# A change to a kernel

A Trainium2 kernel in raw Bass. Each change is traced through the code before it is run; then its result is given, and at the end why.

## The inputs

From the reference program:

~~~python
kernel_name = 'mk_xattn_ffn_d4_seqx_r8_ec0af7'
~~~

The reference program's inputs, by name, type and shape:

~~~text
x: float32 [2, 512, 128]
ctx_1024: float32 [2, 77, 128]
mask_BxS2_bk0: bool [2, 77]
mask_1xSxS2_ff0: float32 [1, 512, 77]
L0_xattn_W_Q: float32 [128, 128]
L0_xattn_b_Q: float32 [128]
L0_xattn_W_K: float32 [128, 128]
L0_xattn_b_K: float32 [128]
L0_xattn_W_V: float32 [128, 128]
L0_xattn_b_V: float32 [128]
L0_xattn_W_O: float32 [128, 128]
L0_xattn_b_O: float32 [128]
L0_ffn_gate_w: float32 [8, 128]
L0_ffn_gate_b: float32 [8]
L0_ffn_w1: float32 [8, 256, 128]
L0_ffn_b1: float32 [8, 256]
L0_ffn_w3: float32 [8, 256, 128]
L0_ffn_b3: float32 [8, 256]
L0_ffn_w2: float32 [8, 128, 128]
L0_ffn_b2: float32 [8, 128]
L0_ffn_sw1: float32 [256, 128]
L0_ffn_sb1: float32 [256]
L0_ffn_sw3: float32 [256, 128]
L0_ffn_sb3: float32 [256]
L0_ffn_sw2: float32 [128, 128]
L0_ffn_sb2: float32 [128]
L1_xattn_W_v: float32 [128, 128]
L1_xattn_W_k: float32 [128, 128]
L1_xattn_W_q: float32 [128, 128]
L1_xattn_W_o: float32 [128, 128]
L1_xattn_b_o: float32 [128]
L1_ffn_ln_g: float32 [128]
L1_ffn_ln_b: float32 [128]
L1_ffn_w_qkv: float32 [3072, 128]
L1_ffn_w_lo: float32 [128, 1024]
L1_ffn_rt_q: float32 [2, 128]
L1_ffn_rt_kv: float32 [2, 128]
L1_ffn_qnorm_g: float32 [2, 128]
L1_ffn_cnorm_g: float32 [2, 128]
L1_ffn_null_kv: float32 [2, 2, 16, 1, 64]
L1_ffn_w_q: float32 [2, 1024, 128]
L1_ffn_w_kv: float32 [2, 2048, 128]
L1_ffn_w_out: float32 [2, 128, 1024]
L2_xattn_kernel_q: float32 [128, 128]
L2_xattn_bias_q: float32 [128]
L2_xattn_kernel_k: float32 [128, 128]
L2_xattn_bias_k: float32 [128]
L2_xattn_kernel_v: float32 [128, 128]
L2_xattn_bias_v: float32 [128]
L2_ffn_t_emb: float32 [4, 128]
L2_ffn_sw1: float32 [128, 256]
L2_ffn_sb1: float32 [256]
L2_ffn_sw3: float32 [128, 256]
L2_ffn_sb3: float32 [256]
L2_ffn_sw2: float32 [256, 128]
L2_ffn_sb2: float32 [128]
L2_ffn_w1: float32 [8, 128, 128]
L2_ffn_b1: float32 [8, 128]
L2_ffn_w2: float32 [8, 128, 128]
L2_ffn_b2: float32 [8, 128]
L3_xattn_W: float32 [128, 256]
L3_xattn_b: float32 [128]
L3_ffn_w_router: float32 [128, 8]
L3_ffn_w1: float32 [8, 128, 512]
L3_ffn_b1: float32 [8, 512]
L3_ffn_w2: float32 [8, 512, 128]
L3_ffn_b2: float32 [8, 128]
~~~

## The kernel

This version passes the check below. Parts that the changes do not touch are left out, as marked.

~~~python
import math
from contextlib import ExitStack
import numpy as np
import concourse.bass as bass
from concourse import mybir
ALU = mybir.AluOpType
ACT = mybir.ActivationFunctionType
AX = mybir.AxisListType
F32 = mybir.dt.float32
BF16 = mybir.dt.bfloat16
U8 = mybir.dt.uint8
D = 128
B, S = 2, 512
T = B * S
NK = 77
H = 16
DH = 8
E = 8
W = 64
NW = S // W
NR = NW - 1
G = 2
NQ, NKV = 32, 128
NCTX = S - W
PAIRS = H // 2
IN1 = 1024
DH1 = 64
F3 = 512
LN_EPS = 1e-5
FAR = -float(2 ** 100)
NCH = 10
HK = H * NK
STAGES = 8
UP_BANKS, UP_AHEAD = 6, 8
LEAST_NORMAL = float(np.finfo(np.float32).tiny)
SMALL_LOADS = 16 * 3
L1F_LOADS = 16 * 3
L0_COLS = {"WQ": 128, "WK": 128, "WV": 128, "WO": 128, "gate": 8, "w1": 2048, "w3": 2048, "w2": 1024,
           "sw1": 256, "sw3": 256, "sw2": 128}
L1X_COLS = {"WQ": 128, "WK": 128, "WV": 128, "WO": 128}
L1F_COLS = {"q": IN1, "qr": IN1, "k": IN1, "kr": IN1, "v": IN1, "lo": IN1,
            "gq": G * IN1, "gk": G * IN1, "gv": G * IN1, "gout": G * IN1}
L2_COLS = {"WQ": 128, "WK": 128, "WV": 128, "sw1": 256, "sw3": 256, "sw2": 256,
           "W1": 128, "W2": 128, "router": 8}
HASH_COLS = {"w1": 1024, "w2": 1024}
L3_COLS = {"w1": E * F3, "w2": E * F3}
CONST_COLS = {"ident": 128, "mean": 128, "center": 128, "ctx": B * NK, "headmask": H, "tri": E * E,
              "gb0": E, "spread": NCH * 128, "blocks": NCH * (D + H), "rope": 2 * S, "band": 128,
              "lmask": 4 * NK, "cdneg": NCTX, "iota": 128}
BIAS_NAMES = (["bQ", "bK", "bV", "bO", "sb2_0"] + [f"b1_{i}" for i in range(18)] + [f"b3_{i}" for i in range(18)]
              + ["bo1", "lng", "lnb", "qg0", "qg1", "cg0", "cg1", "bq2", "bk2", "bv2"]
              + ["sb1_0", "sb1_1", "sb3_0", "sb3_1", "sb2"] + [f"hb1_{e}" for e in range(E)]
              + [f"hba_{c}" for c in range(8)] + [f"hbb_{c}" for c in range(8)] + ["b3x"]
              + [f"gb1_{i}" for i in range(4 * E)]
              + [f"nk_{i}" for i in range(G * PAIRS)] + [f"nv_{i}" for i in range(G * PAIRS)])
def offsets(cols):
    out, at = {}, 0
    for name, n in cols.items():
        out[name] = (at, n)
        at += n
    return out, at
L0_AT, L0_N = offsets(L0_COLS)
L1X_AT, L1X_N = offsets(L1X_COLS)
L1F_AT, L1F_N = offsets(L1F_COLS)
L2_AT, L2_N = offsets(L2_COLS)
HASH_AT, HASH_N = offsets(HASH_COLS)
L3_AT, L3_N = offsets(L3_COLS)
C_AT, C_N = offsets(CONST_COLS)
BIAS_AT = {n: i for i, n in enumerate(BIAS_NAMES)}
HEADS_OF_BANK = [(0, 6), (6, 12), (12, 16)]
LOCAL_UNITS = PAIRS
QUADS = H // 4
UNITS = PAIRS + G * B * QUADS
def routed(u):
    r = u - LOCAL_UNITS
    return r // (B * QUADS), r // QUADS % B, r % QUADS, r
def unit_steps(u):
    if u < LOCAL_UNITS:
        return [(u, b, w) for b in range(B) for w in range(NW)]
    return [(u, routed(u)[1], w) for w in range(NR)]
STEPS = [s for u in range(UNITS) for s in unit_steps(u)]
def step_keys(u, w):
    return W if w == 0 else 2 * W
KEYS_B = W + (NR - 1) * NKV
def keys_at(w):
    return 0 if w == 0 else W + (w - 1) * NKV
GATHERS = [(b, w, g) for g in range(G) for b in range(B) for w in range(2, NR)]
K1 = NKV + 1
ROUTED_Q = 2 * NR * 128
ROUTED_K = 2 * NR * K1
ROUTED_V = NR * 256
ROUTED_N = ROUTED_Q + ROUTED_K + ROUTED_V
ARENA = 13604
CD_ITERS = 20
CD_EPS = [max(4.0 * 0.7 ** i, 0.03) for i in range(CD_ITERS)]
CD_LAST = max(4.0 * 0.7 ** CD_ITERS, 0.03)
CD_ROWS = B * NR * G
CD_Q = 32
CD_P = CD_Q + CD_ROWS
LOGK_KV = math.log(min(NKV * 9.0 / 8.0, float(NCTX)))
LOGK_Q = math.log(min(NQ * 9.0 / 8.0, float(W)))
TOPK_ROUNDS = NKV // 8
Q_ROUNDS = NQ // 8
def cd_row(b, w, g):
    return (b * NR + w) * G + g
UNIT_FIRST, UNIT_END = {}, {}
for _i, (_u, _b, _w) in enumerate(STEPS):
    UNIT_FIRST.setdefault(_u, _i)
    UNIT_END[_u] = _i + 1
CD_ITEMS = CD_ITERS + TOPK_ROUNDS + 2
START_PIECES = [0, 1, 2, 3, 8, 9]
START_LATER = {4: 0, 5: 1, 6: 2, 7: 3, 10: 4, 11: 5}
ROPE_PIECES, LOCAL_PIECES = 8, 12
QS = S // 2
PIECES_AT = [4, 5, 6, 7, 8, 9, 10, 11, 12, 13, 14, 15]
GATHERS_AT = [5, 6, 7, 8, 9]
LATER_GATHERS_AT = [1, 4]
FIRST_ROUTED_AT = [10, 11, 11, 12, 12, 13, 14, 14, 15]
ROUTED_PIECES_AT = [0, 1, 2, 2, 3, 4, 5, 5, 6]
CIB_AT = [1, 3]
TURN_LAG, VALUE_LAG, OUT_LAG = 4, 6, 8
CD_PITCH = 2.75
CLEARS_AT = [20, UNIT_FIRST[LOCAL_UNITS - 1] + 6, UNIT_FIRST[LOCAL_UNITS - 1] + 7, UNIT_FIRST[LOCAL_UNITS] + 5]
def l1f_schedule():
    out = [(kind, 0, piece) for piece in START_PIECES for kind in ("proj", "read")]
    cd, taking = list(range(CD_ITEMS)), []
    gathered = hot = 0
    n = len(STEPS)
    def pair(kind, i):
        return [(kind, j) for j in (i, i + 1) if 0 <= j < n]
    def works(i):
        nonlocal gathered, hot
        items = []
        if i >= n:
            return items
        u, b, w = STEPS[i]
        k = i - UNIT_FIRST[u]
        pieces_at = PIECES_AT if u + 1 < LOCAL_UNITS else FIRST_ROUTED_AT if u + 1 == LOCAL_UNITS else ROUTED_PIECES_AT
        gather_at = ()
        if u >= LOCAL_UNITS and routed(u)[2] < QUADS - 1 and gathered < len(GATHERS_AT) * (routed(u)[3] // QUADS + 2):
            gather_at = LATER_GATHERS_AT
        if u == LOCAL_UNITS - 1:
            assert not cd
            gather_at = GATHERS_AT
            items += [(name,) for name, at in (("chosen", 0), ("turn_q", 2), ("gather_q", 4)) if at == k]
        if (u >= LOCAL_UNITS or u == LOCAL_UNITS - 1 and k >= 2) and hot < min(gathered + 2, len(GATHERS)):
            items.append(("onehot", hot))
            hot += 1
        if k in gather_at and gathered < len(GATHERS):
            items.append(("gather", gathered))
            gathered += 1
        if u == 0:
            items += [(kind, 0, p) for p, at in START_LATER.items() if at == k for kind in ("proj", "read")]
        if u + 1 < UNITS:
            for p, at in enumerate(pieces_at):
                if at == k:
                    items += [("proj", u + 1, p), ("read", u + 1, p)]
        if u == UNITS - 1:
            items += [("cib", c) for c, at in enumerate(CIB_AT) if at == k]
        if taking:
            items.append(("cd_take", taking.pop()))
        if cd and i >= 4 + CD_PITCH * (CD_ITEMS - len(cd)):
            items.append(("cd", cd.pop(0)))
            if CD_ITERS < items[-1][1] <= CD_ITERS + TOPK_ROUNDS:
                taking.append(items[-1][1])
        items += [("clear", c) for c, at in enumerate(CLEARS_AT) if at == i]
        return items
    for i in range(0, n + OUT_LAG + 2, 2):
        if i == n + OUT_LAG:
            out.append(("total", 0))
        out += pair("score", i)
        out += pair("turn", i - TURN_LAG)
        out += works(i)
        out += pair("sum", i)
        out += pair("value", i - VALUE_LAG)
        out += [("out", STEPS[j][0]) for j in (i - OUT_LAG, i - OUT_LAG + 1)
                if 0 <= j < n and j + 1 == UNIT_END[STEPS[j][0]]]
        out += works(i + 1)
    assert gathered == hot == len(GATHERS)
    return out
SCHEDULE = l1f_schedule()
PIECES = [(x[1], x[2]) if x[0] == "proj" else (x[1], x[0]) for x in SCHEDULE
          if x[0] in ("proj", "gather", "cib") or x[0] == "out" and x[1] >= LOCAL_UNITS]
PROJ_NO = {x: i for i, x in enumerate(PIECES)}
PROJECTED = [x for x in PIECES if x[1] not in ("out", "gather", "cib")]
def reader(u, piece):
    if piece == "out":
        return "result"
    if piece == "gather":
        return "scalar"
    if piece == "cib":
        return "scalar"
    return "vector" if (piece < ROPE_PIECES if u < LOCAL_UNITS else piece >= 5) else "scalar"
READ_OUT = [(reader(*x), sum(reader(*p) == reader(*x) for p in PIECES[:i + 1])) for i, x in enumerate(PIECES)]
def projected_no(u, piece):
    return PROJECTED.index((u, piece)) + 1
def build(nc, dram, out, stop=STAGES):
    ctx = ExitStack()
    with ctx:
        def sb(name, shape, dt=F32):
            return ctx.enter_context(nc.sbuf_tensor(name, shape, dt))
        def sem(name):
            return ctx.enter_context(nc.semaphore(name))
        ps = ctx.enter_context(nc.psum_tensor("ps", [128, 8, 512], F32))
        const = sb("const", [128, C_N])
        bias = sb("bias", [128, len(BIAS_NAMES)])
        rows = sb("rows", [E, 256])
        null_v = sb("null_v", [128, G * IN1])
        routing = sb("routing", [128, 4 * CD_ROWS + G])
        padmask = sb("padmask", [128, B * NK], U8)
        shared_w = sb("shared_w", [128, 8192])
        w_1x = sb("w_1x", [128, L1X_N])
        w_1f = sb("w_1f", [128, L1F_N])
        w_2 = sb("w_2", [128, L2_N])
        xT = sb("xT", [128, T])
        z = sb("z", [128, T])
        y = sb("y", [128, T])
        ln = sb("ln", [128, 3 * T])
        sq, rstd = ln[:, T:2 * T], ln[:, 2 * T:3 * T]
        arena = sb("arena", [128, ARENA])
        small = sb("small", [128, 512])
        eps_c = sb("eps_c", [128, 1])
        root_c = sb("root_c", [128, 1])
        def C(name):
            a, n = C_AT[name]
            return const[:, a:a + n]
        def bcol(name):
            return bias[:, BIAS_AT[name]:BIAS_AT[name] + 1]
        def W0(name):
            a, n = L0_AT[name]
            return shared_w[:, a:a + n]
        def W1(name):
            a, n = L1X_AT[name]
            return w_1x[:, a:a + n]
        def WF(name):
            a, n = L1F_AT[name]
            return w_1f[:, a:a + n]
        def W2(name):
            a, n = L2_AT[name]
            return w_2[:, a:a + n]
        def WH(name):
            a, n = HASH_AT[name]
            return const[:, C_AT["spread"][0] + a:C_AT["spread"][0] + a + n]
        def W3(name):
            a, n = L3_AT[name]
            return shared_w[:, a:a + n]
        ident = C("ident")
        mean_w, center_w = C("mean"), C("center")
        ctxT = C("ctx")
        headmask = C("headmask")
        spread = C("spread")
        blocks = C("blocks").rearrange("p (c n) -> p c n", n=D + H)
        def half(t, b):
            return t[:, b * S:(b + 1) * S]
        class Arena:
            def __init__(self, base, size):
                self.base, self.size, self.at = base, size, 0
            def take(self, n):
                assert self.at + n <= self.size, (self.at, n)
                a = self.base[:, self.at:self.at + n]
                self.at += n
                return a
        a = Arena(arena, ARENA)
        kbd = a.take(B * HK)
        vbd = a.take(B * NCH * (D + H)).rearrange("p (j n) -> p j n", n=D + H)
        sc_sb = [a.take(HK) for _ in range(2)]
        pr_sb = [a.take(HK) for _ in range(2)]
        pt_sb = a.take(NCH * 128)
        qT = a.take(T)
        oT = a.take(T)
        a = Arena(shared_w[:, L0_N:8192], 8192 - L0_N)
        v_sb = a.take(B * D)
        o_sb = [a.take(D) for _ in range(2)]
        a = Arena(arena, ARENA)
        cw_row = [a.take(T) for _ in range(2)]
        cmp_gt, cmp_eq = cw_row[0][:, 0:E * E * 8], cw_row[0][:, E * E * 8:]
        cwT = a.take(T)
        g3 = [a.take(S) for _ in range(2)]
        l3 = [a.take(S) for _ in range(2)]
        gg = [a.take(S) for _ in range(2)]
        ll = [a.take(S) for _ in range(2)]
        sg = [a.take(S) for _ in range(2)]
        gcl = [a.take(S) for _ in range(2)]
        lg = [a.take(S) for _ in range(2)]
        act_sb = [a.take(S) for _ in range(3)]
        hw = [a.take(S) for _ in range(3)]
        a = Arena(arena, ARENA)
        lb = [a.take(ROUTED_N) for _ in range(2)]
        qbd = [t[:, 0:B * NW * 128] for t in lb]
        kk = [t[:, B * NW * 128:B * NW * 128 + B * S] for t in lb]
        vv = [t[:, B * NW * 128 + B * S:B * NW * 128 + B * S + B * 7 * 128] for t in lb]
        s_t = [w_1x[:, k * 128:(k + 1) * 128] for k in range(4)]
        p_t = [a.take(130) for _ in range(4)]
        pt_pair = [a.take(256) for _ in range(2)]
        pt_t = [pt_pair[k // 2][:, k % 2 * 128:(k % 2 + 1) * 128] for k in range(4)]
        cd = a.take(4 * NCTX)
        cd_s, cd_u, cd_e, cd_pos = (cd[:, k * NCTX:(k + 1) * NCTX] for k in range(4))
        rq = [lb[0][:, 0:ROUTED_Q], cd[:, 0:ROUTED_Q], lb[1][:, 0:ROUTED_Q]]
        rk = [lb[0][:, ROUTED_Q:ROUTED_Q + ROUTED_K], w_1f[:, 0:ROUTED_K], lb[1][:, ROUTED_Q:ROUTED_Q + ROUTED_K]]
        rv = [lb[0][:, ROUTED_Q + ROUTED_K:], w_1f[:, ROUTED_K:ROUTED_K + ROUTED_V],
              lb[1][:, ROUTED_Q + ROUTED_K:]]
        onehot = [w_1f[:, ROUTED_K + ROUTED_V + k * S:ROUTED_K + ROUTED_V + (k + 1) * S] for k in range(2)]
        assert ROUTED_K + ROUTED_V + 2 * S <= L1F_AT["lo"][0]
        a = Arena(shared_w, 8192)
        xk = [a.take(B * KEYS_B) for _ in range(G)]
        xq = [a.take(B * NR * NQ) for _ in range(G)]
        zt = a.take(T)
        onehot_q = a.take(CD_ROWS * NQ)
        back_q = a.take(B * G * NR * W)
        zr = back_q[:, 0:T]
        res = [a.take(2 * D) for _ in range(1)]
        o_u = [ln[:, T:2 * T], ln[:, 2 * T:3 * T]]
        ropes = [ln[:, 0:S], ln[:, S:2 * S]]
        a = Arena(arena, ARENA)
        k2 = a.take(B * NK)
        v2 = a.take(B * D)
        q2 = a.take(T)
        s2 = a.take(8 * NK)
        p2 = a.take(8 * NK)
        pt2 = a.take(T)
        a = Arena(arena, ARENA)
        h1s = [a.take(S) for _ in range(2)]
        h3s = [a.take(S) for _ in range(2)]
        ff = [a.take(S) for _ in range(4)]
        he = [a.take(2 * 128) for _ in range(2)]
        hh = [a.take(2 * 128) for _ in range(2)]
        sa = Arena(small, 512)
        mx = [sa.take(H) for _ in range(2)]
        rinv = [sa.take(H) for _ in range(2)]
        logits, gmax, biased, cw = sa.take(64), sa.take(8), sa.take(64), sa.take(64)
        expo, rank = sa.take(64), sa.take(64)
        cd_smax, cd_m, cd_sum, cd_ln, cd_nega, cd_c, cd_logk = (sa.take(1) for _ in range(7))
        negmax, psums, prec = sa.take(8), sa.take(8), sa.take(8)
        selcol, count, cinv = sa.take(CD_ROWS), sa.take(B * NR), sa.take(B * NR)
        mx2, sum2 = sa.take(8), sa.take(8)
        csum, part2 = sa.take(2), sa.take(2)
        bsum = sa.take(8)
        maskf = sb("maskf", [128, B * NK])
        cd_top = sb("cd_top", [CD_P, 8])
        cd_sel = sb("cd_sel", [CD_P, W])
        pos_t = sb("pos_t", [128, 4 * CD_P])
        loaded = {n: sem("ld_" + n) for n in ("const", "bias", "x", "L0", "L0x", "L1x", "L1f", "L2", "hash", "L3", "small")}
        s_xt = sem("s_xt")
        s_x = sem("s_x")
        s_center, s_sq, s_var, s_rstd, s_y = (sem(n) for n in ("s_center", "s_sq", "s_var", "s_rstd", "s_y"))
        dve_link, act_link, pool_link = sem("dve_link"), sem("act_link"), sem("pool_link")
        s_const = sem("s_const")
        s_cw = sem("s_cw")
        cw_dram = nc.dram_tensor("expert_weights", (2, E, T), F32).ap()
        s_out_t, s_out_c, s_out = sem("s_out_t"), sem("s_out_c"), sem("s_out")
        heads_events = ("kv", "read", "vsb", "vrep", "bd", "qp", "q", "score", "sub", "exp", "pt", "ptc", "pv", "o", "ot",
                        "otc", "wo")
        xs = [{k: sem(f"x{n}_{k}") for k in heads_events} for n in range(2)]
        gt = [{k: sem(f"g{i}_{k}") for k in ("lg", "sub", "exp", "cw", "tr", "cwt", "row0", "row1")} for i in range(2)]
        m0 = {k: sem(f"m0_{k}") for k in ("up", "c3", "gcl", "sig", "act", "wg", "l", "hw", "dn", "ll")}
        m3 = {k: sem(f"m3_{k}") for k in ("up", "gelu", "hw", "dn")}
        f1 = {k: sem(f"f1_{k}") for k in ("z2", "rs", "rms", "xq", "xk", "rt", "cds", "proj", "projc", "rope", "score",
                                          "max", "exp", "rec", "nrm", "turn", "ptc", "pv", "oc", "cdm", "cdx", "cdl",
                                          "selt", "selc", "cib", "zero", "acc",
                                          "projca", "nrm_r", "zr", "ztp", "zt", "smt", "smc", "ohq", "gq", "gqc", "oh", "gk", "clear",
                                          "wo", "res", "pos")}
        x2 = {k: sem(f"x2_{k}") for k in ("kv", "kc", "vc", "qp", "qc", "sc", "sub", "exp", "nrm", "pt", "ptc", "pv")}
        f2 = {k: sem(f"f2_{k}") for k in ("up", "c1", "h", "e", "ge", "he", "dn", "bs")}
        x3 = {k: sem(f"x3_{k}") for k in ("cs", "p2", "p1")}
        read_events = {"vector": f1["projc"], "scalar": f1["projca"], "result": f1["res"]}
        def read_out(n):
            engine, count = READ_OUT[n]
            return read_events[engine], count
        def scores(i):
            return ps[:, 4 + i // 2 % 2, i % 2 * 256:(i % 2 + 1) * 256]
        def expert_of(k):
            return (k // 2 - 1) % (E + 1), k % 2
        def up_bank(n):
            return 2 + n % 3 * 2
        SPREAD_CHUNKS = ((0, 4), (4, 8), (8, 10))
        SPREAD_BANKS = ((6, 7, 4), (2, 3, 5))
        class Link:
            def __init__(self, eng, s):
                self.eng, self.s, self.n = eng, s, 0
            def __call__(self, ins):
                self.n += 1
                ins.then_inc(self.s, 1)
                self.eng.wait_ge(self.s, self.n)
        def x_ready(stage):
            return 2 * stage + 2
        LN_OF = [0, 1, 2, 3, 5, 6, 7, 8]
        LN_LOCAL = 4
        RMS = 9
        def outputs_before(u, b):
            return 2 * u + b if u < LOCAL_UNITS else LOCAL_UNITS + u
# ... lines 391 to 409 left out
            def expert_rows(i, hidden_used, steps, first):
                sp.wait_ge(gt[i]["cwt"], 1)
                sp.dma_start(cw_dram[i], cwT[0:E, :]).then_inc(s_cw, 16)
                sp.wait_ge(s_cw, 16 * (i + 1))
                for e in range(E):
                    if e >= 2:
                        sp.wait_ge(hidden_used, first + steps * (e - 1))
                    sp.dma_start(cw_row[e % 2], cw_dram[i, e:e + 1, :].to_broadcast([128, T])).then_inc(gt[i][f"row{e % 2}"], 16)
# ... lines 418 to 439 left out
        def _(pe):
            def mm(o, l, r, start=True, stop=True):
                return nc.tensor.matmul(o, l, r, start=start, stop=stop, skip_group_check=True)
            def norm(n, src, ready, between=None):
                for b in range(B):
                    ready(b)
                    mm(ps[:, b, :], center_w, half(src, b)).then_inc(s_center, 1)
                if between:
                    between()
                for b in range(B):
                    pe.wait_ge(s_sq, 2 * n + b + 1)
                    mm(ps[:, 2 + b, :], mean_w, half(sq, b)).then_inc(s_var, 1)
            def ln_of(stage, between=None):
                norm(LN_OF[stage], xT, lambda b: pe.wait_ge(s_x, x_ready(stage) - 1 + b), between)
            def context(i, wt):
                pe.wait_ge(loaded[("L0x", "L1x")[i]], 16)
                mm(ps[:, 4, 0:B * NK], wt("WK"), ctxT)
                for b in range(B):
                    last = mm(ps[0:NK, 5, b * D:(b + 1) * D], ctxT[:, b * NK:(b + 1) * NK], wt("WV"))
                last.then_inc(xs[i]["kv"], 1)
            def heads(i, wt):
                x = xs[i]
                n = LN_OF[2 * i]
                def spread_values(b, k):
                    c0, c1 = SPREAD_CHUNKS[k]
                    for c in range(c0, c1):
                        m = min(128, HK - 128 * c)
                        last = mm(ps[0:m, SPREAD_BANKS[b][k], (c - c0) * 128:(c - c0 + 1) * 128],
                                  spread[0:NK, 128 * c:128 * c + m], v_sb[0:NK, b * D:(b + 1) * D])
                    last.then_inc(x["vrep"], 1)
# ... lines 470 to 478 left out
                for k in range(3):
                    spread_values(1, k)
                def score(t):
                    if t == 0:
                        pe.wait_ge(x["q"], 2)
                        pe.wait_ge(x["bd"], 7)
                    else:
                        pe.wait_ge(x["read" if i == 0 else "sub"], t)
                    for k, (h0, h1) in enumerate(HEADS_OF_BANK):
                        last = mm(ps[:, k, 0:(h1 - h0) * NK], qT[:, t * 128:(t + 1) * 128],
                                  kbd[:, (t // 4) * HK + h0 * NK:(t // 4) * HK + h1 * NK])
                    last.then_inc(x["score"], 1)
                def turn(t):
                    pe.wait_ge(x["exp"], t + 1)
                    for k, (c0, c1) in enumerate(((0, 4), (4, 8), (8, 10))):
                        if t >= 1:
                            pe.wait_ge(x["ptc"], 3 * (t - 1) + k + 1)
                        for c in range(c0, c1):
                            m = min(128, HK - 128 * c)
                            last = nc.tensor.transpose(ps[0:m, 3 + k, (c - c0) * 128:(c - c0 + 1) * 128],
                                                       pr_sb[t % 2][:, 128 * c:128 * c + m], ident)
                        last.then_inc(x["pt"], 1)
                def value(t):
                    pe.wait_ge(x["ptc"], 3 * t + 3)
                    if t >= 1:
                        pe.wait_ge(x["o"], t)
                    for c in range(NCH):
                        m = min(128, HK - 128 * c)
                        last = mm(ps[:, 6, 0:D + H], pt_sb[0:m, c * 128:(c + 1) * 128],
                                  vbd[0:m, (t // 4) * NCH + c, :], start=(c == 0), stop=(c == NCH - 1))
                    last.then_inc(x["pv"], 1)
                def back(t):
                    pe.wait_ge(x["o"], t + 1)
                    if t >= 4 and t % 4 == 0:
                        pe.wait_ge(x["otc"], t // 4)
                    nc.tensor.transpose(ps[:, 7, (t % 4) * 128:(t % 4 + 1) * 128], o_sb[t % 2], ident)\
                        .then_inc(x["ot"], 1)
                score(0)
                for t in range(8 + 1):
                    if t >= 1:
                        turn(t - 1)
                    if t + 1 < 8:
                        score(t + 1)
                    if t >= 1:
                        value(t - 1)
                    if t >= 2:
                        back(t - 2)
# ... lines 526 to 529 left out
            def gate(i, wg, n):
                g = gt[i]
                pe.wait_ge(s_y, 2 * n + 2)
                for t in range(8):
                    last = mm(ps[:, 7, t * E:(t + 1) * E], y[:, t * 128:(t + 1) * 128], wg)
                last.then_inc(g["lg"], 1)
            def gate_turn(i):
                g = gt[i]
                pe.wait_ge(g["cw"], 1)
                for t in range(8):
                    last = nc.tensor.transpose(ps[0:E, 6 + t // 4, (t % 4) * 128:(t % 4 + 1) * 128],
                                               cw[:, t * E:(t + 1) * E], ident)
                last.then_inc(g["tr"], 1)
# ... lines 543 to 545 left out
                def up(n):
                    k, odd = n // 2, n % 2
                    e, b = expert_of(k)
                    if n >= 3:
                        pe.wait_ge(m0["ll"] if (n - 3) % 2 else m0["gcl"], (n - 3) // 2 + 1)
                    w1 = W0("w1")[:, e * 256:(e + 1) * 256] if e < E else W0("sw1")
                    w3 = W0("w3")[:, e * 256:(e + 1) * 256] if e < E else W0("sw3")
                    c = slice(odd * 128, (odd + 1) * 128)
                    mm(ps[:, up_bank(n) + 1, :], w3[:, c], half(y, b)).then_inc(m0["up"], 1)
                    mm(ps[:, up_bank(n), :], w1[:, c], half(y, b)).then_inc(m0["up"], 1)
                def down(k):
                    e, b = expert_of(k)
                    pe.wait_ge(m0["hw"], k + 1)
                    w = W0("w2")[:, e * 128:(e + 1) * 128] if e < E else W0("sw2")
                    mm(ps[:, b, :], w, hw[k % 3], start=(e == E), stop=(e == E - 1)).then_inc(m0["dn"], 1)
# ... lines 561 to 574 left out
            def l1f():
# ... lines 576 to 596 left out
                def proj(u, piece):
# ... lines 598 to 639 left out
                    last.then_inc(f1["proj"], 1)
                def score(i):
                    u, b, w = STEPS[i]
                    nk = step_keys(u, w)
                    if i == 0:
# ... lines 645 to 651 left out
                    if i >= 4 and i % 2 == 0:
                        pe.wait_ge(f1["max"] if STEPS[i - 3][0] < LOCAL_UNITS else f1["exp"], i - 2)
                    o = scores(i)
                    if u < LOCAL_UNITS:
# ... lines 656 to 658 left out
                    else:
                        r = routed(u)[3] % 3
                        for j in range(2):
                            k0 = (j * NR + w) * K1
                            last = mm(o[:, 0:nk + 1], rq[r][:, (j * NR + w) * 128:(j * NR + w + 1) * 128],
                                      rk[r][:, k0:k0 + nk + 1], start=(j == 0), stop=(j == 1))
                    last.then_inc(f1["score"], 1)
                def turn(i):
                    u, b, w = STEPS[i]
                    if u < LOCAL_UNITS:
                        pe.wait_ge(f1["nrm"], i + 1)
                    else:
                        pe.wait_ge(f1["nrm_r"], i + 1 - UNIT_FIRST[LOCAL_UNITS])
                    if i >= 2 and i % 2 == 0:
                        pe.wait_ge(f1["ptc"], i // 2)
                    c0, m = (0 if u < LOCAL_UNITS else 1), step_keys(u, w)
                    nc.tensor.transpose(ps[0:m, 6, i % 2 * 128:(i % 2 + 1) * 128], p_t[i % 4][:, c0:c0 + m], ident)\
                        .then_inc(f1["turn"], 1)
                def value(i):
                    u, b, w = STEPS[i]
                    m = step_keys(u, w)
                    if i % 2 == 0:
# ... lines 681 to 726 left out
                def chosen():
                    pe.wait_ge(f1["pos"], 1)
                    pe.wait_ge(*read_out(PROJ_NO[LOCAL_UNITS - 1, LOCAL_PIECES - 1]))
                    for t in range(4):
                        m = min(128, NCTX - 128 * t)
                        last = nc.tensor.transpose(ps[0:m, 2, t * CD_P:(t + 1) * CD_P],
                                                   cd_pos[0:CD_P, 128 * t:128 * t + m], ident[0:CD_P, 0:CD_P])
                    last.then_inc(f1["selt"], 1)
                def turn_q():
                    pe.wait_ge(f1["ohq"], 1)
                    for bg in range(B * G):
                        for k, m in ((0, 4 * NQ), (1, (NR - 4) * NQ)):
                            c0 = bg * NR * NQ + k * 4 * NQ
                            last = nc.tensor.transpose(ps[0:m, 3, (bg * 2 + k) * W:(bg * 2 + k + 1) * W],
                                                       onehot_q[0:W, c0:c0 + m], ident[0:W, 0:W])
                    last.then_inc(f1["smt"], 1)
# ... lines 743 to 768 left out
                def inverse_counts(b):
                    n = PROJ_NO[b, "cib"]
                    pe.wait_ge(*read_out(n - 2))
                    for w in range(NR):
                        last = mm(ps[:, 2 + n % 2, (w + 1) * W:(w + 2) * W],
                                  cinv[0:W, b * NR + w:b * NR + w + 1].to_broadcast([W, 128]), ident[0:W, 0:W])
                    last.then_inc(f1["cib"], 1)
                for item in SCHEDULE:
                    if item[0] == "proj":
                        proj(item[1], item[2])
                    elif item[0] == "cib":
                        inverse_counts(item[1])
                    elif item[0] == "score":
                        score(item[1])
                    elif item[0] == "turn":
                        turn(item[1])
                    elif item[0] == "value":
                        value(item[1])
                    elif item[0] == "out":
                        result(item[1])
# ... lines 789 to 841 left out
                def classes(e):
                    c0 = 3 * e % 8
                    return c0, (c0 + 3) % 8
                def down(e):
                    pe.wait_ge(f2["he"], e + 1)
                    for k, c in enumerate(classes(e)):
                        for b in range(B):
                            last = mm(ps8[:, b, :, c], WH("w2")[:, e * 128:(e + 1) * 128],
                                      hh[e % 2][:, k * 128 + b * 64:k * 128 + (b + 1) * 64], start=False,
                                      stop=(e == E - 1))
                    last.then_inc(f2["dn"], 1)
# ... lines 853 to 862 left out
            def l3x():
                n = LN_OF[6]
                pe.wait_ge(x3["cs"], 1)
                mm(ps[:, 4, 0:B], W2("W2"), csum).then_inc(x3["p2"], 1)
                for b in range(B):
                    pe.wait_ge(s_y, 2 * n + b + 1)
                    mm(ps[:, b, :], W2("W1"), half(y, b)).then_inc(x3["p1"], 1)
            def l3f():
                gate(1, W2("router"), LN_OF[7])
                pe.wait_ge(loaded["L3"], 32)
                NT = F3 // 128
                n_t = 2 * E * NT
                def down(k):
                    eb, f = k // NT, k % NT
                    e, b = eb // 2, eb % 2
                    pe.wait_ge(m3["hw"], k + 1)
                    c = (e * NT + f) * 128
                    mm(ps[:, b, :], W3("w2")[:, c:c + 128], hw[k % 3], start=False,
                       stop=(e == E - 1 and f == NT - 1)).then_inc(m3["dn"], 1)
                def up(k):
                    eb, f = k // NT, k % NT
                    e, b = eb // 2, eb % 2
                    if k >= UP_BANKS:
                        pe.wait_ge(m3["gelu"], k - UP_BANKS + 1)
                    mm(ps[:, 2 + k % UP_BANKS, :], W3("w1")[:, (e * NT + f) * 128:(e * NT + f + 1) * 128], half(y, b))\
                        .then_inc(m3["up"], 1)
# ... lines 889 to 924 left out
        def _(dve):
            link = Link(dve, dve_link)
            V = nc.vector
            def norm(n, dst, between=None):
                if between:
                    between()
                for b in range(B):
                    dve.wait_ge(s_rstd, 2 * n + b + 1)
                    if n == LN_LOCAL:
                        link(V.scalar_tensor_tensor(half(dst, b), ps[:, b, :], bcol("lng"), half(rstd, b),
                                                    ALU.mult, ALU.mult))
                        V.tensor_scalar(half(dst, b), half(dst, b), bcol("lnb"), None, ALU.add).then_inc(s_y, 1)
                    else:
                        V.tensor_tensor(half(dst, b), ps[:, b, :], half(rstd, b), ALU.mult).then_inc(s_y, 1)
            def add_out(sem_, n, bank0, b_col):
                for b in range(B):
                    dve.wait_ge(sem_, n + b)
                    V.scalar_tensor_tensor(half(xT, b), ps[:, bank0 + b, :], b_col, half(xT, b), ALU.add, ALU.add)\
                        .then_inc(s_x, 1)
            def context(i):
                x = xs[i]
                dve.wait_ge(loaded["bias"], 16)
                dve.wait_ge(x["kv"], 1)
                V.tensor_copy(v_sb[0:NK, 0:B * D], ps[0:NK, 5, 0:B * D]).then_inc(x["vsb"], 1)
                for b in range(B):
                    kin = ps[:, 4, b * NK:(b + 1) * NK].unsqueeze(1).to_broadcast([128, H, NK])
                    kout = kbd[:, b * HK:(b + 1) * HK].rearrange("p (h k) -> p h k", k=NK)
                    hm = headmask.unsqueeze(2).to_broadcast([128, H, NK])
                    last = V.scalar_tensor_tensor(kout, kin, bcol("bK") if i == 0 else 0.0, hm, ALU.add, ALU.mult)
                last.then_inc(x["bd"], 1)
            def heads(i):
# ... lines 956 to 971 left out
                def soft(t):
                    dve.wait_ge(x["score"], t + 1)
                    if t >= 2:
                        dve.wait_ge(x["exp"], t - 1)
# ... lines 976 to 998 left out
                def outp(t):
                    dve.wait_ge(x["pv"], t + 1)
                    if t >= 2:
                        dve.wait_ge(x["ot"], t - 1)
                    r = rinv[t % 2]
                    link(V.reciprocal(r, ps[:, 6, D:D + H]))
                    V.tensor_tensor(o_sb[t % 2].rearrange("p (h d) -> p h d", d=DH),
                                    ps[:, 6, 0:D].rearrange("p (h d) -> p h d", d=DH),
                                    r.unsqueeze(2).to_broadcast([128, H, DH]), ALU.mult).then_inc(x["o"], 1)
# ... lines 1008 to 1016 left out
                def e3(t):
                    return t.rearrange("p (t e) -> p t e", e=E)
# ... lines 1019 to 1078 left out
            def finish(k):
                e, b = expert_of(k)
                dve.wait_ge(m0["wg"], k + 1)
                if k >= 3:
                    dve.wait_ge(m0["dn"], k - 2)
                if e < E:
                    dve.wait_ge(gt[0][f"row{e % 2}"], 16 * (e // 2 + 1))
                    V.tensor_tensor(hw[k % 3], act_sb[k % 3], half(cw_row[e % 2], b), ALU.mult).then_inc(m0["hw"], 1)
                else:
                    V.tensor_copy(hw[k % 3], act_sb[k % 3]).then_inc(m0["hw"], 1)
            def l1f():
# ... lines 1090 to 1152 left out
                def take(k):
                    link(V.match_replace(cd_e[0:CD_P, :], cd_top[:, :], cd_e[0:CD_P, :], -1.0))
                    if k - CD_ITERS == Q_ROUNDS - 1:
                        link(V.tensor_scalar(cd_sel[CD_Q:CD_P, :], cd_e[CD_Q:CD_P, 0:W], -0.5, None, ALU.is_lt))
                def rope(u, piece):
                    dve.wait_ge(f1["proj"], projected_no(u, piece))
                    r = ROPE_PIECES * u + piece
                    if r >= 2:
                        dve.wait_ge(f1["rope"], r - 1)
                    V.tensor_tensor(ropes[r % 2], ps[:, 2 + PROJ_NO[u, piece] % 2, :],
                                    C("rope")[:, piece % 2 * S:(piece % 2 + 1) * S], ALU.mult)\
                        .then_inc(f1["projc"], 1)
                def best(i):
                    u, b, w = STEPS[i]
                    nk = step_keys(u, w)
                    if i % 2 == 0:
                        dve.wait_ge(f1["score"], i + 2)
                    m = negmax[:, i % 8:i % 8 + 1]
                    if u < LOCAL_UNITS:
# ... lines 1172 to 1179 left out
                def recip(i):
                    if i % 2 == 0:
                        dve.wait_ge(f1["exp"], i + 2)
                        V.reciprocal(prec[:, i % 8:i % 8 + 2], psums[:, i % 8:i % 8 + 2]).then_inc(f1["rec"], 1)
                def turned(i):
                    if i % 2 == 1:
                        return
                    m = [step_keys(u, w) for u, b, w in STEPS[i:i + 2]]
                    dve.wait_ge(f1["turn"], i + 2)
                    if i >= 4:
# ... lines 1190 to 1196 left out
                    last.then_inc(f1["ptc"], 1)
                def values(u, piece):
                    n = PROJ_NO[u, piece]
                    g, b, quad, r = routed(u)
# ... lines 1201 to 1247 left out
                def turned_q():
                    dve.wait_ge(f1["smt"], 1)
                    dve.wait_ge(f1["clear"], 1)
                    src = ps[:, 3, :].rearrange("p (n k t) -> p n k t", k=2, t=W)
                    dst = back_q.rearrange("p (n w t) -> p n w t", w=NR, t=W)
                    for w in range(NR):
                        p = slice(w % 4 * NQ, (w % 4 + 1) * NQ)
                        last = V.tensor_copy(dst[p, :, w, :], src[p, :, w // 4, :])
                    last.then_inc(f1["smc"], 1)
                def total(b):
                    dve.wait_ge(f1["acc"], LOCAL_UNITS + B * (G - 1) + b + 1)
                    dve.wait_ge(*read_out(PROJ_NO[b, "cib"]))
                    link(V.tensor_tensor(half(ln, b)[:, W:S], half(ln, b)[:, W:S], ps[:, b, W:S], ALU.mult))
                    V.tensor_tensor(half(xT, b)[:, 0:W], half(xT, b)[:, 0:W], ps[:, b, 0:W], ALU.add)
                    V.tensor_tensor(half(xT, b)[:, W:S], half(xT, b)[:, W:S], half(ln, b)[:, W:S], ALU.add)\
                        .then_inc(s_x, 1)
                def one_hot(k):
                    b, w, g = GATHERS[k]
                    if k >= 2:
                        dve.wait_ge(f1["gk"], k - 1)
                    row = cd_row(b, w, g)
                    for t in range(w // 2 + 1):
                        m = min(128, NCTX - 128 * t)
                        last = V.tensor_scalar(onehot[k % 2][0:m, t * 128:(t + 1) * 128], C("iota")[0:m],
                                               pos_t[0:m, t * CD_P + row:t * CD_P + row + 1], None, ALU.is_equal)
                    last.then_inc(f1["oh"], 1)
                for item in SCHEDULE:
                    if item[0] == "read" and item[1] < LOCAL_UNITS and item[2] < ROPE_PIECES:
                        rope(item[1], item[2])
                    elif item[0] == "score":
                        best(item[1])
                    elif item[0] == "sum":
# ... lines 1280 to 1286 left out
                    elif item[0] == "read" and item[1] >= LOCAL_UNITS and item[2] >= 5:
                        values(item[1], item[2])
                    elif item[0] == "out" and item[1] >= LOCAL_UNITS:
                        result(item[1])
# ... lines 1291 to 1347 left out
            def l3x():
                link(V.tensor_reduce(csum, ctxT.rearrange("p (b k) -> p b k", k=NK), AX.X, ALU.add))
                V.tensor_scalar(csum, csum, 1.0 / NK, None, ALU.mult).then_inc(x3["cs"], 1)
                dve.wait_ge(x3["p2"], 1)
                link(V.tensor_scalar(part2, ps[:, 4, 0:B], bcol("b3x"), None, ALU.add))
                for b in range(B):
                    dve.wait_ge(x3["p1"], b + 1)
                    V.scalar_tensor_tensor(half(xT, b), ps[:, b, :], part2[:, b:b + 1], half(xT, b),
                                           ALU.add, ALU.add).then_inc(s_x, 1)
            def l3f():
                gate(1)
                NT = F3 // 128
# ... lines 1360 to 1384 left out
        def _(act):
            link = Link(act, act_link)
            A = nc.scalar.activation
            def logexp():
                nc.scalar.preload_act_table_set("natural_log_exp_and_others")
            def inv_root(n, b, bank, scale, bias_):
                link(A(half(rstd, b), ps[:, bank, :], ACT.Ln, bias=bias_, scale=scale))
                return A(half(rstd, b), half(rstd, b), ACT.Exp, scale=-0.5)
            def norm(n):
                for b in range(B):
                    act.wait_ge(s_center, 2 * n + b + 1)
                    A(half(sq, b), ps[:, b, :], ACT.Square).then_inc(s_sq, 1)
                for b in range(B):
                    act.wait_ge(s_var, 2 * n + b + 1)
                    inv_root(n, b, 2 + b, 1.0, eps_c[:, 0:1]).then_inc(s_rstd, 1)
# ... lines 1400 to 1408 left out
                def soft(t):
                    act.wait_ge(x["sub"], t + 1)
                    if t >= 2:
                        act.wait_ge(x["pt"], 3 * (t - 1))
                    A(pr_sb[t % 2], sc_sb[t % 2], ACT.Exp, scale=scale).then_inc(x["exp"], 1)
                def turned(t):
                    for k, (c0, c1) in enumerate(((0, 4), (4, 8), (8, 10))):
                        act.wait_ge(x["pt"], 3 * t + k + 1)
                        if t >= 1:
                            act.wait_ge(x["pv"], t)
                        if c1 < 10:
                            last = A(pt_sb[:, c0 * 128:c1 * 128], ps[:, 3 + k, :], ACT.Identity)
                        else:
                            A(pt_sb[:, 8 * 128:9 * 128], ps[:, 5, 0:128], ACT.Identity)
                            m = HK - 9 * 128
                            last = A(pt_sb[0:m, 9 * 128:10 * 128], ps[0:m, 5, 128:256], ACT.Identity)
                        last.then_inc(x["ptc"], 1)
                def back(b):
                    act.wait_ge(x["ot"], 4 * b + 4)
                    if i == 0:
                        A(half(oT, b), ps[:, 7, :], ACT.Identity, bias=bcol("bV")).then_inc(x["otc"], 1)
                    else:
                        A(half(oT, b), ps[:, 7, :], ACT.Identity).then_inc(x["otc"], 1)
# ... lines 1432 to 1439 left out
            def gate(i):
                act.wait_ge(gt[i]["sub"], 1)
                A(expo, logits, ACT.Exp).then_inc(gt[i]["exp"], 1)
# ... lines 1443 to 1459 left out
            def l1f():
# ... lines 1461 to 1503 left out
                def soft(i):
                    u, b, w = STEPS[i]
                    nk = step_keys(u, w)
                    act.wait_ge(f1["max"], i + 1 if u < LOCAL_UNITS else i // 2 * 2 + 2)
                    if i >= 4:
                        act.wait_ge(f1["turn"], i - 3)
                    if u < LOCAL_UNITS:
                        o, src, scale = p_t[i % 4][:, 0:nk], s_t[i % 4][:, 0:nk], -1.0
                    else:
                        o, src, scale = p_t[i % 4][:, 0:nk + 1], scores(i)[:, 0:nk + 1], 1.0
                    A(o, src, ACT.Exp, bias=negmax[:, i % 8:i % 8 + 1], scale=scale,
                      accum_out=psums[:, i % 8:i % 8 + 1]).then_inc(f1["exp"], 1)
                def normalise(i):
                    u, b, w = STEPS[i]
                    act.wait_ge(f1["rec"], i // 2 + 1)
                    p = p_t[i % 4][:, 0:step_keys(u, w)]
                    A(p, p, ACT.Identity, scale=prec[:, i % 8:i % 8 + 1]).then_inc(f1["nrm"], 1)
                def valued(i):
                    u, b, w = STEPS[i]
                    if w < (NW if u < LOCAL_UNITS else NR) - 1:
                        return
# ... lines 1525 to 1538 left out
                def descent(k):
                    if k < CD_ITERS:
                        if k >= 1:
                            act.wait_ge(f1["cdm"], k)
                        link(A(cd_e[0:CD_P, :], cd_u[0:CD_P, :], ACT.Exp, scale=1.0 / CD_EPS[k],
                               accum_out=cd_sum[0:CD_P, :]))
                        A(cd_ln[0:CD_P, :], cd_sum[0:CD_P, :], ACT.Ln).then_inc(f1["cdl"], 1)
                    elif k == CD_ITERS:
                        act.wait_ge(f1["cdm"], CD_ITERS)
                        A(cd_e[0:CD_P, :], cd_u[0:CD_P, :], ACT.Exp, scale=1.0 / CD_LAST).then_inc(f1["cdx"], 1)
                def gathered_q():
                    act.wait_ge(f1["gq"], 1)
                    for g in range(G):
                        for h in range(2):
                            n = (NR + h) // 2
                            src = ps[:, 2 + h, :].rearrange("p (b n g q) -> p b n g q", b=B, g=G, q=NQ)[:, :, 0:n, g, :]
                            dst = xq[g].rearrange("p (b w q) -> p b w q", b=B, q=NQ)[:, :, 1 - h:NR:2, :]
                            last = A(dst, src, ACT.Identity, scale=bcol(f"qg{g}"))
                    last.then_inc(f1["gqc"], 1)
                def gathered(k):
                    b, w, g = GATHERS[k]
                    act.wait_ge(f1["gk"], k + 1)
                    k0 = b * KEYS_B + keys_at(w)
                    A(xk[g][:, k0:k0 + NKV], ps[:, 2 + PROJ_NO[k, "gather"] % 2, 0:NKV], ACT.Identity,
                      scale=bcol(f"cg{g}")).then_inc(f1["projca"], 1)
                def inverse_counts(b):
                    n = PROJ_NO[b, "cib"]
                    act.wait_ge(f1["cib"], b + 1)
                    A(half(ln, b)[:, W:S], ps[:, 2 + n % 2, W:S], ACT.Identity).then_inc(f1["projca"], 1)
# ... lines 1568 to 1571 left out
                for item in SCHEDULE:
                    if item[0] == "cib":
                        inverse_counts(item[1])
                    elif item[0] == "read":
                        projected(item[1], item[2])
                    elif item[0] == "score":
                        soft(item[1])
                    elif item[0] == "sum" and STEPS[item[1]][0] < LOCAL_UNITS:
                        normalise(item[1])
                    elif item[0] == "value":
                        valued(item[1])
                    elif item[0] == "cd":
# ... lines 1584 to 1588 left out
            def l2x():
                for b in range(B):
                    act.wait_ge(x2["qp"], b + 1)
                    A(half(q2, b), ps[:, b, :], ACT.Identity, bias=bcol("bq2")).then_inc(x2["qc"], 1)
                for b in range(B):
                    act.wait_ge(x2["sub"], b + 1)
                    A(p2[:, b * 4 * NK:(b + 1) * 4 * NK], s2[:, b * 4 * NK:(b + 1) * 4 * NK], ACT.Exp)\
                        .then_inc(x2["exp"], 1)
# ... lines 1597 to 1610 left out
            def l3f():
                gate(1)
                nc.scalar.preload_act_table(ACT.Gelu_apprx_tanh)
                NT = F3 // 128
                for k in range(2 * E * NT):
                    e, f = k // NT // 2, k % NT
                    act.wait_ge(m3["up"], k + 1)
                    if k >= 3:
                        act.wait_ge(m3["hw"], k - 2)
                    A(act_sb[k % 3], ps[:, 2 + k % UP_BANKS, :], ACT.Gelu_apprx_tanh, bias=bcol(f"gb1_{e * NT + f}"))\
                        .then_inc(m3["gelu"], 1)
# ... lines 1622 to 1629 left out
        def _(pool):
            link = Link(pool, pool_link)
            P = nc.gpsimd
            def l0f():
                for k in range(2 * (E + 1)):
                    j = k % 2
                    pool.wait_ge(m0["l"], k + 1)
                    pool.wait_ge(m0["sig"], k + 1)
                    if k >= 3:
                        pool.wait_ge(m0["hw"], k - 2)
                    P.tensor_tensor(act_sb[k % 3], lg[j], sg[j], ALU.mult).then_inc(m0["wg"], 1)
            def l1f():
# ... lines 1642 to 1664 left out
                def normalise(i):
                    m = step_keys(STEPS[i][0], STEPS[i][2])
                    pool.wait_ge(f1["rec"], i // 2 + 1)
                    p = p_t[i % 4][:, 1:1 + m]
                    P.tensor_scalar(p, p, prec[:, i % 8:i % 8 + 1], None, ALU.mult).then_inc(f1["nrm_r"], 1)
                def clear(k):
                    if k == 0:
                        pool.wait_ge(f1["zt"], 2)
                        pool.wait_ge(f1["xk"], G * B)
                    else:
                        pool.wait_ge(*((f1["pv"], UNIT_END[LOCAL_UNITS - 2]), (f1["selt"], 1),
                                       (f1["pv"], UNIT_END[LOCAL_UNITS - 1]))[k - 1])
                    P.memset(back_q if k == 0 else rq[k - 1], 0.0).then_inc(f1["clear"], 1)
                for item in SCHEDULE:
                    if item[0] == "read" and item[1] < LOCAL_UNITS and item[2] < ROPE_PIECES:
                        rope(item[1], item[2])
                    elif item[0] == "sum" and STEPS[item[1]][0] >= LOCAL_UNITS:
                        normalise(item[1])
                    elif item[0] == "clear":
# ... lines 1684 to 1688 left out
def _layout(x):
    def pack(cols, parts, p=128):
        a = np.zeros((p, sum(cols.values())), np.float32)
        at = 0
        for name, n in cols.items():
            v = parts[name]
            a[:v.shape[0], at:at + v.shape[1]] = v
            at += n
        return a
    def tiles(w, n):
        return w.reshape(n, 128, -1).transpose(1, 0, 2).reshape(128, -1)
    def experts(w):
        return w.transpose(1, 0, 2).reshape(w.shape[1], -1)
    def glu(w):
        w = w.reshape(-1, w.shape[-2] // 2, 2, w.shape[-1])
        return w.transpose(3, 0, 2, 1).reshape(D, -1)
# ... lines 1705 to 1791 left out
def kernel(**inputs):
    import concourse.bacc as _bacc
    from concourse.bass_utils import run_bass_kernel_spmd as _run
    nc = _bacc.Bacc("TRN2", target_bir_lowering=False, num_devices=1)
    arrays = _layout(inputs)
    dram = {n: nc.dram_tensor("in_" + n, a.shape, mybir.dt.from_np(a.dtype), kind="ExternalInput").ap()
            for n, a in arrays.items()}
    out = nc.dram_tensor("out", (B, S, D), F32, kind="ExternalOutput").ap()
    build(nc, dram, out)
    r = _run(nc, [{"in_" + n: a for n, a in arrays.items()}], core_ids=[0])
    return r.results[0]["out"]
~~~

## The check

Each version is built for the chip and then run in the instruction-level simulator with its race detector on. The run must end, and the outputs must be finite and agree with the reference within bounds. A version can fail by a data race, a semaphore race, a deadlock, NaN or inf, wrong values, a read of memory that it has not written, or a refusal by the build. The simulator fills memory that was never written with NaN and refuses most reads of bytes that still belong to an earlier tile. The race detector takes semaphore waits and drains, with what follows from them, as order. Queue order serves between TensorE's matmuls and transposes, except in the row-tile case below; on another engine it does not order a compute instruction's write after an earlier compute instruction's read, whatever the distance. It also counts as data races, when nothing orders them, two engines on one PSUM bank and 32-partition quadrant, reads included; two matmuls from different row tiles of one tiling mode into one bank and quadrant; and two Pool instructions in which different Q7 cores both read or both write the same 16 partitions, the cores being counted from each operand's start partition. A wait on an engine's compute instruction covers its earlier compute instructions. Most reads of SBUF or PSUM bytes last written under another tensor's name are refused, padding included.

## Change 1, to the kernel above

~~~diff
--- before.py
+++ after.py
@@ -112,7 +112,7 @@
 START_LATER = {4: 0, 5: 1, 6: 2, 7: 3, 10: 4, 11: 5}
 ROPE_PIECES, LOCAL_PIECES = 8, 12
 QS = S // 2
-PIECES_AT = [4, 5, 6, 7, 8, 9, 10, 11, 12, 13, 14, 15]
+PIECES_AT = [1, 2, 3, 5, 6, 7, 9, 10, 11, 13, 14, 15]
 GATHERS_AT = [5, 6, 7, 8, 9]
 LATER_GATHERS_AT = [1, 4]
 FIRST_ROUTED_AT = [10, 11, 11, 12, 12, 13, 14, 14, 15]
@@ -126,6 +126,7 @@
     cd, taking = list(range(CD_ITEMS)), []
     gathered = hot = 0
     n = len(STEPS)
+    deferred = []
     def pair(kind, i):
         return [(kind, j) for j in (i, i + 1) if 0 <= j < n]
     def works(i):
@@ -168,14 +169,17 @@
     for i in range(0, n + OUT_LAG + 2, 2):
         if i == n + OUT_LAG:
             out.append(("total", 0))
-        out += pair("score", i)
+        out += pair("score", i) + deferred
         out += pair("turn", i - TURN_LAG)
         out += works(i)
         out += pair("sum", i)
-        out += pair("value", i - VALUE_LAG)
+        values = pair("value", i - VALUE_LAG)
+        later = [x for x in values[1:] if STEPS[x[1]][2] == 0]
+        out += values[:len(values) - len(later)]
         out += [("out", STEPS[j][0]) for j in (i - OUT_LAG, i - OUT_LAG + 1)
                 if 0 <= j < n and j + 1 == UNIT_END[STEPS[j][0]]]
         out += works(i + 1)
+        deferred = later
     assert gathered == hot == len(GATHERS)
     return out
 SCHEDULE = l1f_schedule()
~~~

### Trace

1. The hunks, in order.
 - `PIECES_AT` goes from steps 4..15 to `[1, 2, 3, 5, 6, 7, 9, 10, 11, 13, 14, 15]`. It places `proj`/`read` of unit u+1 for local units, and so touches PSUM banks 2 and 3 through `PROJ_NO % 2`, `ropes[r % 2]`, `lb[(u+1) % 2]`, and semaphores `proj`, `projc`, `rope`.
 - `deferred = []` is added in `l1f_schedule`.
 - The loop emits `deferred` after the score pair. The second value of a pair whose `w` is 0 moves one iteration later. This touches `value`/`valued`, and `pv`.

2. Deferred values. Local units start at multiples of 16 and `w == 0` falls at k = 0 and 8, both even, so the odd member of a local pair never has `w == 0`. Routed units start at 128, 135, 142, ...; the first odd start is 135. Pair (134, 135) is emitted at i = 140: value(134) stays, and value(135) goes after score(142), score(143) at i = 142. value(136) follows at the end of i = 142, so PE's order of values stays 134, 135, 136 and the `pv` count keeps its meaning.

3. Does the deferral create a cycle? At i = 142 turn(138) comes after value(135). PE's score(142) waits for `exp` at 140 on step 139 at most, and soft(139) waits for `turn` at 136, issued at i = 138. That is all older than value(135). On ScalarE, `valued` returns for `w` below NR-1, so value(135) adds nothing there. The last pair (238, 239) falls at i = 244, and 239 has w = 6. The loop runs to i = 248, so nothing is lost at the end. The waits inside `value` are partly left out; the printed order shows no new trouble.

4. Earlier pieces, in a middle unit, u = 3. Piece 0 of unit 4 is now issued at k = 1. It targets `lb[0]`, last used by unit 2. Unit 2's last scores precede this on PE, and its values 14, 15 come at k = 4. The Pool code that guards the destination is left out, so this rests on unseen lines. The order in unit 3 is pieces 0..11 rising, after unit 3's own pieces, all issued during unit 2.

5. Earlier pieces, first unit, u = 0. Here two lists meet. `START_PIECES` emits (0,0), (0,1), (0,2), (0,3), (0,8), (0,9). `START_LATER = {4: 0, 5: 1, 6: 2, 7: 3, 10: 4, 11: 5}` emits the rest of unit 0 at k = 0..5, and in `works` its items come before those of unit u+1. So:
 - k = 0: (0,4)
 - k = 1: (0,5), then (1,0)
 - k = 2: (0,6), then (1,1)
 - k = 3: (0,7), then (1,2)
 
 Before the change (1,0) came at k = 4, after (0,7).

6. Does any counter assume unit order? `PROJ_NO`, `READ_OUT` and `projected_no` are computed from the schedule and adapt. VectorE's `rope` does not: `r = ROPE_PIECES * u + piece`, then `if r >= 2: dve.wait_ge(f1["rope"], r - 1)`. This guards `ropes[r % 2]` and reads as one increment per rope, since r-1 increments mean ropes 0..r-2 are done. By hand: (0,0)..(0,3) are r = 0..3; (0,4) is r = 4 and waits for 3; (0,5) is r = 5 and waits for 4. Then (1,0) is r = 8 and waits for `rope` at 7.

7. Can `rope` reach 7 there? VectorE has written ropes for six pieces only: 0..5. Pool walks the same schedule through `if item[0] == "read" and item[1] < LOCAL_UNITS and item[2] < ROPE_PIECES: rope(...)`, and its body is left out. A seventh Pool rope would be for (1,0), whose product VectorE has not yet written; with one increment per piece the count stops at 6. The next pieces, (0,6) and (0,7), stand behind the blocked wait in VectorE's own stream. ScalarE's and Pool's queues are strict FIFO in the Trainium skill, and a wait likewise holds what VectorE's stream has after it.

8. What follows from the block: VectorE issues no `best` for steps 2 and 3, so `max` stops and ScalarE's soft(2) waits for it. PE comes to a halt too, at the first wait that needs VectorE's reads or copies. No engine can supply the missing increment.

9. Weighing. The deferral looks sound on the printed lines. The early destination write in step 4 is only a possibility behind unseen code. The rope count of 7 against six available is met at step 1 of unit 0 on every schedule. It depends on one increment per rope, which the slot guard and the previously rising order support. The forecast is a deadlock.

Verdict before the run: it deadlocks (chance of passing: 4 in 100).

### Result

The version deadlocked.

~~~text
DeadlockException: Deadlock detected!
simulate(): machine quiescent with 63 timeline(s) still parked — deadlock:
  core 0 I-5055: parked on SemWait { wait: SyncWait { sync_type: semaphore, id: 199, ant_name: Some("f1_rope"), wait_mode: sem_ge_imm, wait_value: Some(7), wait_reg: None }, receive_overhead_ns: 7 }
  core 0 I-7837: parked on SemWait { wait: SyncWait { sync_type: semaphore, id: 201, ant_name: Some("f1_max"), wait_mode: sem_ge_imm, wait_value: Some(3), wait_reg: None }, receive_overhead_ns: 8 }
  core 0 I-88: parked on SemWait { wait: SyncWait { sync_type: semaphore, id: 112, ant_name: Some("s_x"), wait_mode: sem_ge_imm, wait_value: Some(10), wait_reg: None }, receive_overhead_ns: 0 }
[cut]
~~~

## Trying a fix

Steps 6 and 7 found it: `f1_rope` at 7 is `rope(1, 0)` with r = 8 after six ropes; `f1_max` at 3 is `soft(2)`, as in step 8. Unit 1 must follow (0, 7); Pool's left-out `rope` likely shares the numbering, so the schedule is mended. The message is cut.

~~~diff
--- before.py
+++ after.py
@@ -137,5 +137,5 @@
         u, b, w = STEPS[i]
         k = i - UNIT_FIRST[u]
-        pieces_at = PIECES_AT if u + 1 < LOCAL_UNITS else FIRST_ROUTED_AT if u + 1 == LOCAL_UNITS else ROUTED_PIECES_AT
+        pieces_at = range(4, 16) if u == 0 else PIECES_AT if u + 1 < LOCAL_UNITS else FIRST_ROUTED_AT if u + 1 == LOCAL_UNITS else ROUTED_PIECES_AT
         gather_at = ()
         if u >= LOCAL_UNITS and routed(u)[2] < QUADS - 1 and gathered < len(GATHERS_AT) * (routed(u)[3] // QUADS + 2):
~~~

During unit 0 the pieces of unit 1 return to steps 4 to 15, so (1, 0) follows (0, 7) and the rope numbers rise without a gap. Later units keep the new list. The risk lies there: pieces 0 to 2 now precede the last values of the unit before, and Pool's guard on the reused `lb` half is not printed. If it waits for `pv`, a second deadlock could show. A guard on `score` would be harmless. Chance of passing: 77 in 100.

The patched version passed the check.

The run confirms the new list for units 2 to 7 and the deferral, though not on a chip. The patch cures the fault and gives up unit 1's new placement; moving 4 to 7 in `START_LATER` to k = 0 is another, untried place. Pool's numbering was a guess.

## Why change 1 failed

The deciding rule comes from the code. `r = ROPE_PIECES * u + piece` numbers ropes by unit, and the wait for r - 1 expects ropes 0..r-2 to be finished, so the schedule must emit them first. Before the change both tables together kept that order. A chip would hang too: the wait can be met only after instructions that stand behind it in VectorE's own stream.

The trace in hindsight. The forecast was right. Steps 5 to 7 decided it and hold. Step 7 rested on Pool's left-out `rope` body for one increment per piece. Step 4 left the early write of `lb[0]` open. In the patched version piece 0 of units 2 to 7 is issued at k = 1 of the unit before it. That is ahead of the values of the last four steps of the unit whose `lb` half it reuses, two units back: values 12 and 13 come at k = 2, and 14 and 15 at k = 4. That ran without a finding; the lines that guard the half are not printed. The deferral of step 2 stands unchanged in the patched version.

To carry over. When a schedule table is moved, check every wait whose count is computed from a fixed numbering such as `ROPE_PIECES * u + piece`. Merge all lists that feed the schedule, `START_LATER` here, by hand at the first unit.
